# A change to a kernel

A Trainium2 kernel in raw Bass. Each change is traced through the code before it is run; then its result is given, and at the end why.

## The inputs

From the reference program:

~~~python
kernel_name = 'mk_hybrid_d1_jaxref_r8_9f1d19'
~~~

The reference program's inputs, by name, type and shape:

~~~text
L0_attn_a_x: float32 [4, 512, 256]
L0_attn_a_Wq: float32 [256, 256]
L0_attn_a_bq: float32 [256]
L0_attn_a_Wk: float32 [256, 256]
L0_attn_a_bk: float32 [256]
L0_attn_a_Wv: float32 [256, 256]
L0_attn_a_bv: float32 [256]
L0_attn_a_Wo: float32 [256, 256]
L0_attn_a_bo: float32 [256]
L0_attn_b_Wv: float32 [256, 256]
L0_attn_b_Wg: float32 [256, 256]
L0_attn_b_bg: float32 [256]
L0_attn_b_Wq: float32 [256, 256]
L0_attn_b_bq: float32 [256]
L0_attn_b_Wo: float32 [256, 256]
L0_ffn_W1: float32 [1024, 256]
L0_ffn_W2: float32 [256, 1024]
L0_ffn_W3: float32 [1024, 256]
~~~

## The kernel

This version passes the check below. Parts that the changes do not touch are left out, as marked.

~~~python
from contextlib import ExitStack
import concourse.bass as bass
from concourse import mybir
F32 = mybir.dt.float32
F32R = mybir.dt.float32r
ALU = mybir.AluOpType
ACT = mybir.ActivationFunctionType
AX = mybir.AxisListType
P = 128
BATCH, SEQ, D = 4, 512, 256
HEADS, HD = 16, 16
HID = 1024
TT = SEQ // P
KD = D // P
GROUPS = 4
GH = HEADS // GROUPS
# ... lines 17 to 28 stand in the diff
EPS = 1e-5
DECAY = 0.95
MSCALE = float((1.0 - DECAY) ** 0.5)
QI, KI = 0, 1
def build(nc, x, wq, wk, wv, wo, bqk_d, bv, bo, mv_, mg, mq, bgq_d, mo, w1, w2, w3, ident_d, had_d, out):
    ctx = ExitStack()
    with ctx:
        def sb(name, shape, dt=F32):
            return ctx.enter_context(nc.sbuf_tensor(name, shape, dt))
        def sem(name):
            return ctx.enter_context(nc.semaphore(name))
        X = sb("X", [P, BATCH * TT, D])
# ... lines 41 to 44 left out
        ring = sb("ring", [P, GROUPS, 2, GH, SEQ], F32R)
        PR = sb("PR", [P, 8, SEQ])
# ... lines 47 to 51 left out
        OT = sb("OT", [P, SEQ // 32, 32])
        OTn = sb("OTn", [P, SEQ // 32, 32])
        AOf = sb("AOf", [P, SEQ])
        AOh = sb("AOh", [P, GROUPS, SEQ], F32R)
        AOl = sb("AOl", [P, GROUPS, SEQ], F32R)
        WAh = sb("WAh", [P, 3, KD, D], F32R)
        WAl = sb("WAl", [P, 3, KD, D], F32R)
        WOh = sb("WOh", [P, GROUPS, D], F32R)
        WOl = sb("WOl", [P, GROUPS, D], F32R)
        bqk = sb("bqk", [P, 4])
        bgq = sb("bgq", [P, 4])
        bvt = sb("bvt", [P, D])
# ... lines 64 to 70 stand in the diff
        bst = sb("bst", [P, BATCH * TT, 6])
        mom = sb("mom", [P, BATCH * TT, 2])
        veps = sb("veps", [P, BATCH * TT])
# ... lines 74 to 79 left out
        PS = ctx.enter_context(nc.psum_tensor("PS", [P, 8, SEQ], F32))
        OB, MB = PS[:, 6, :], PS[:, 7, :]
        qscr = nc.dram_tensor("qk_scratch", [BATCH, 2, 2, 2, HD, HEADS // 2, SEQ], F32, kind="Internal").ap()
        mscr = nc.dram_tensor("max_scratch", [GROUPS, 2 * GH * TT, P // 32, 32], F32, kind="Internal").ap()
        wscr = nc.dram_tensor("weight_scratch", [4, P, KD * HID], F32, kind="Internal").ap()
        W_UP, W_LIN, W_DOWN, W_MEM = range(4)
        def parts(slot):
            v = ring[:, slot, :, :, :].rearrange("p a h n -> p a (h n)")
            return v[:, 0, :], v[:, 1, :]
        def quarter(slot, i):
            return tuple(v[:, i * SEQ:(i + 1) * SEQ] for v in parts(slot))
        x_in = [sem(f"x_in{b}") for b in range(BATCH)]
# ... lines 92 to 99 stand in the diff
                             "x_lo"))
        qk_ready, qk_f, qk_hi, qk_lo, v_ready, v_copied, vp_ready, bo_added = (
            sem(n) for n in ("qk_ready", "qk_f", "qk_hi", "qk_lo", "v_ready", "v_copied", "vp_ready", "bo_added"))
        scr_out = [sem("scr_out0"), sem("scr_out1")]
        ring_in = [sem(f"ring_in{g}") for g in range(GROUPS)]
        s1_ready, max_done, mh_done, ml_done, mt_ready, mscr_out = (
            sem(n) for n in ("s1_ready", "max_done", "mh_done", "ml_done", "mt_ready", "mscr_out"))
        mrow_in = [sem(f"mrow_in{g}") for g in range(GROUPS)]
        st_ready, exp_done, av_done, ot_done, rec_done, otn_done, aof_ready, aoh_done, aol_done, wo_ready, x_done = (
            sem(n) for n in ("st_ready", "exp_done", "av_done", "ot_done", "rec_done", "otn_done", "aof_ready",
                             "aoh_done", "aol_done", "wo_ready", "x_done"))
        scr_w = [sem(f"scr_w{g}") for g in range(4)]
        w_in = [sem(f"w_in{g}") for g in range(4)]
        lhi_done, llo_done, mem_hi, mem_lo = (sem(n) for n in ("lhi_done", "llo_done", "mem_hi", "mem_lo"))
        g_ready, u_ready, sg_done, hf_done, hh_done, hl_done, y_ready = (
            sem(n) for n in ("g_ready", "u_ready", "sg_done", "hf_done", "hh_done", "hl_done", "y_ready"))
        bg_ready, bq_ready, bv_ready, bsg_done, bsq_done, bst2_done, scan_done, load_done, lh_done, ll_done = (
            sem(n) for n in ("bg_ready", "bq_ready", "bv_ready", "bsg_done", "bsq_done", "bst2_done", "scan_done",
                             "load_done", "lh_done", "ll_done"))
        out_done = sem("out_done")
        def windows(eng, slot, tail):
            for k in range(TURN):
                slot(0, k, True, False)
            with eng.Fori(0, BATCH - 1) as b:
                for k in range(TURN, SLOTS):
                    slot(b, k, False, False)
                for k in range(TURN):
                    slot(b + 1, k, False, False)
            for k in range(TURN, SLOTS):
                slot(BATCH - 1, k, False, True)
            tail(BATCH)
        block = ctx.enter_context(nc.Block())
        @block.sync
        def _(sp):
            xv = x.rearrange("b (t p) d -> b p t d", p=P)
            sp.dma_start(X[:, 0:TT, :], xv[0, :, :, :]).then_inc(x_in[0], DMA)
            for i, w in enumerate((wq, wk)):
                sp.dma_start(qf[:, i, :].rearrange("p (k n) -> p k n", k=KD),
                             w.rearrange("(k p) n -> p k n", p=P)).then_inc(wqk_in, DMA)
            sp.dma_start(xf[:, 0, :].rearrange("p (k n) -> p k n", k=KD),
                         wv.rearrange("(k p) n -> p k n", p=P)).then_inc(wv_in, DMA)
            sp.dma_start(ident[:, :], ident_d).then_inc(ident_in, DMA)
            sp.dma_start(bqk[:, :], bqk_d).then_inc(bias_in, DMA)
            sp.dma_start(PR[:, 0:4, :].rearrange("p a (u n) -> p (a u) n", n=D),
# ... lines 144 to 171 stand in the diff
                        if qk == QI:
                            src = qscr[b, qk, a, mt, :, h0:h0 + GH, :].rearrange("r h n -> r (h n)")
                            src = src.unsqueeze(0).broadcast_to([2, HD, GH * SEQ])
                        else:
                            src = qscr[b, qk, :, mt, :, h0:h0 + GH, :].rearrange("a r h n -> a r (h n)")
                        sp.dma_start(dst, src).then_inc(ring_in[g], DMA)
            def max_rows(b, g):
                sp.wait_ge(mt_ready, 4 * b + g + 1)
                sp.dma_start(mscr[g, :, :, :].rearrange("k c n -> c k n"), mT[:, :]).then_inc(mscr_out, DMA)
                sp.wait_ge(mscr_out, DMA * (4 * b + g + 1))
                sp.dma_start(ring[MROW:MROW + 2, g, QI, :, :].rearrange("p h n -> p (h n)").bitcast(F32),
                             mscr[g, :, :, :].rearrange("(a k) c n -> a (k c n)", a=2)).then_inc(mrow_in[g], DMA)
            def weights_in(w):
                sp.wait_ge(st_ready, SLOTS * (BATCH - 1) + 16 * (w + 1))
                sp.wait_ge(scr_w[w], (4 if w == W_MEM else 1) * DMA)
                sp.dma_start(parts(w)[1].bitcast(F32), wscr[w, :, :]).then_inc(w_in[w], DMA)
# ... lines 188 to 208 stand in the diff
                    sp.wait_ge(st_ready, SLOTS * b)
                    ring_load(b, 3)
                if i == 9 and not (last and g == 3):
                    max_rows(b + (g + 1) // GROUPS, (g + 1) % GROUPS)
                if not last:
# ... lines 214 to 223 stand in the diff
            for c in range(BATCH):
                sp.wait_ge(x_done, 2 * (BATCH + 2 * BATCH + c + 1))
                sp.dma_start(ov[c, :, :, :], X[:, c * TT:(c + 1) * TT, :]).then_inc(out_done, DMA)
            sp.wait_ge(out_done, DMA * BATCH)
        @block.tensor
        def _(pe):
            def mm(dst, lhsT, rhs, start, stop):
                return nc.tensor.matmul(dst, lhsT, rhs, start=start, stop=stop, skip_group_check=True)
            def split_mm(dst, pairs, start=True, stop=True):
                n = 3 * len(pairs)
                ops = [(l, r) for ll, lh, rl, rh in pairs for l, r in ((ll, rh), (lh, rl), (lh, rh))]
# ... lines 235 to 239 left out
                    last = nc.tensor.transpose(bank[:, t * P:(t + 1) * P], XNs[:, t, dt * P:(dt + 1) * P], ident[:, :])
                last.then_inc(lnT_ready, 1)
            def xt(par, kt):
# ... lines 243 to 249 stand in the diff
                    last = mm(bank, lhsT, xt(0, kt)[r], i == 0, i == 5)
                if part == 2:
                    last.then_inc(qk_ready, 1)
            def project_v(b, half, part, bank=MB):
                ops = [(t, kt, l, w) for t in range(2) for kt in range(KD) for l, w in ((0, WAh), (1, WAl), (1, WAh))]
                for i in range(4 * part, 4 * part + 4):
                    t, kt, l, w = ops[i]
# ... lines 257 to 261 left out
            def out_projection(b, half, part):
                ops = [(t, g, a, w) for t in range(2) for g in range(GROUPS)
                       for a, w in ((AOl, WOh), (AOh, WOl), (AOh, WOh))]
                for i in range(6 * part, 6 * part + 6):
                    t, g, a, w = ops[i]
                    tok = (2 * half + t) * P
# ... lines 268 to 284 stand in the diff
                if i == 0:
                    pe.wait_ge(mrow_in[g], DMA * (b + 1))
                if not (first and k < 2):
                    pe.wait_ge(exp_done, SLOTS * b + k - 1)
                mm(PS[:, k % 2, :], ring[0:MROW + 2, g, KI, j, kt * P:(kt + 1) * P], ring[0:MROW + 2, g, QI, j, :],
                   True, True).then_inc(st_ready, 1)
            def weigh_values(b, g, kt, first=False):
                s = 4 * b + g
                pe.wait_ge(exp_done, 16 * s + 4 * kt + 4)
                if kt == 0:
                    pe.wait_ge(vp_ready, s + 1)
                    if not first:
                        pe.wait_ge(ot_done, s)
                for j in range(GH):
                    last = mm(OB[32 * j:32 * j + 32, :], Vp[:, kt, GH * g + j, :], PR[:, (4 * kt + j) % 8, :],
                              kt == 0, kt == TT - 1)
                last.then_inc(av_done, 1)
            pe.wait_ge(ident_in, DMA)
            pe.wait_ge(xns_ready, 1)
# ... lines 304 to 310 stand in the diff
            pe.wait_ge(w2_in, 2 * DMA)
            pe.wait_ge(qk_f, 2)
            for n in range(FT // 2):
                last = mm(PS[:, n, :], had[:, :], PR[:, n, :], True, True)
            last.then_inc(had_ready, 1)
# ... lines 316 to 322 stand in the diff
                score_qk(0, kk, True)
            def slot(b, k, first, last):
                g, i = k // 16, k % 16
# ... lines 326 to 332 stand in the diff
                    if i > 2:
                        weigh_values(b, g, i // 4 - 1, first and g == 0)
                    elif g:
                        weigh_values(b, g - 1, TT - 1)
                    elif not first:
                        weigh_values(b - 1, GROUPS - 1, TT - 1)
                if not first and (OUT_PE[0] <= k < OUT_PE[0] + 4 or OUT_PE[1] <= k < OUT_PE[1] + 4):
                    if k == OUT_PE[0]:
                        pe.wait_ge(aol_done, 4 * b + 1)
                        pe.wait_ge(v_copied, 2 * b + 2)
                    half = int(k >= OUT_PE[1])
                    if k == OUT_PE[1]:
                        pe.wait_ge(x_done, 2 * b - 1)
                    out_projection(b - 1, half, k - OUT_PE[half])
                if k == LN_PE[0] + 6 * last:
                    pe.wait_ge(xns_ready, b + 2)
                    ln_transpose(b + 1, 0, MB)
                if k == LN_PE[1] + 6 * last:
                    pe.wait_ge(x_f, 2 * b + 3)
                    ln_transpose(b + 1, 1, MB)
# ... lines 353 to 359 stand in the diff
                            project_qk(b + 1, n, k - k0)
                    for half, k0 in enumerate(V_PE):
                        if k == k0 and half == 0:
                            pe.wait_ge(qk_f, 4 * b + 8)
                        elif k == k0:
                            pe.wait_ge(v_copied, 2 * b + 3)
                        if k0 <= k < k0 + 3:
                            project_v(b + 1, half, k - k0)
# ... lines 368 to 374 stand in the diff
                    for t in range(TT):
                        ts = slice(t * P, (t + 1) * P)
                        last = split_mm(PS[:, (7, 5)[t // 2], t % 2 * D:(t % 2 + 1) * D],
                                        [(AOl[:, g, ts], AOh[:, g, ts], WOl[:, g, :], WOh[:, g, :])],
                                        g == 0 and t % 2 == 0, g == GROUPS - 1)
                        if g == GROUPS - 1 and t % 2:
                            last.then_inc(wo_ready, 1)
            windows(pe, slot, tail)
            def ffn_chunk(p, n, f0, par, last):
                w1h, w1l = (v.rearrange("p (k n) -> p k n", k=KD) for v in parts(W_UP))
# ... lines 385 to 395 stand in the diff
                pe.wait_ge(x_lo, 2 * (n + BATCH + 1))
                for f in range(FT):
                    fs = slice(f * P, (f + 1) * P)
                    pe.wait_ge(hf_done, FT * f0 + f + 1)
# ... lines 400 to 414 stand in the diff
                pe.wait_ge(x_lo, 2 * (n + BATCH + 1))
                for m in range(KD):
                    if m:
                        pe.wait_ge(x_done, 2 * (n + BATCH))
# ... lines 419 to 427 left out
                for m in range(KD):
                    pe.wait_ge(ll_done, KD * c0 + m + 1)
                    for t in range(TT):
                        ts = slice(t * P, (t + 1) * P)
# ... lines 432 to 436 left out
            pe.wait_ge(llo_done, 3 * 4)
# ... lines 438 to 447 left out
        def _(act):
            def hi(dst, src, scale=1.0):
                return nc.scalar.activation(dst, src, ACT.Copy, scale=scale)
            def ln_evacuate(L, dt, bank, fresh=False):
                act.wait_ge(lnT_ready, 2 * L + dt + 1)
                if not fresh:
                    act.wait_ge(x_lo, 2 * L - 1 + dt)
                hi(xf[:, dt, :], bank).then_inc(x_f, 1)
            def ln_hi(L, dt, par):
                act.wait_ge(x_f, 2 * L + dt + 1)
                hi(xTh[:, par, dt, :], xf[:, dt, :]).then_inc(x_hi, 1)
# ... lines 459 to 463 left out
            def qk_split(b, n, fresh=False):
# ... lines 465 to 467 left out
                hi(qh[:, n % 2, :], qf[:, n % 2, :]).then_inc(qk_hi, 1)
            def v_evacuate(b, half, bank=MB, fresh=False):
# ... lines 470 to 472 left out
                hi(vst[:, 2 * half:2 * half + 2, :].rearrange("p t n -> p (t n)"), bank).then_inc(v_copied, 1)
            act.wait_ge(wqk_in, 2 * DMA)
            for i in range(2):
                hi(WAh[:, i, :, :].rearrange("p k n -> p (k n)"), qf[:, i, :]).then_inc(whi_done, 1)
            act.wait_ge(wv_in, DMA)
            hi(WAh[:, 2, :, :].rearrange("p k n -> p (k n)"), xf[:, 0, :]).then_inc(whi_done, 1)
            act.wait_ge(wlo_done, 3)
# ... lines 480 to 487 left out
            hi(WOh[:, :, :].rearrange("p g n -> p (g n)"), vst[:, :, :].rearrange("p t n -> p (t n)")).then_inc(whi_done, 1)
            act.wait_ge(had_ready, 1)
            for n in range(FT // 2):
                last = hi(PR[:, n, :], PS[:, n, :], 1.0 / HID ** 0.5)
            last.then_inc(had_copied, 1)
            act.wait_ge(wlo_done, 4)
# ... lines 494 to 504 stand in the diff
                if k % 4 == 0 and not (first and k < 8):
                    act.wait_ge(av_done, 16 * b + k // 4 - 1)
# ... lines 507 to 513 stand in the diff
                    if k == LN_PE[dt] + 6 * last:
                        ln_evacuate(b + 1, dt, MB)
                    if k == LN_PE[dt] + 6 * last + 1:
                        ln_hi(b + 1, dt, 0)
                if not last:
                    for n, k0 in enumerate(QK_PE):
                        if k == k0 + 2:
                            qk_evacuate(b + 1, n)
                        if k == k0 + 3:
# ... lines 523 to 531 stand in the diff
            windows(act, slot, tail)
            def ffn_chunk(n, f0, par, last):
                for f in range(FT):
# ... lines 535 to 541 stand in the diff
                            ln_hi(n + BATCH + 1, dt, 1 - par)
            def mem_chunk(n, par):
                c0 = n - BATCH
                for m in range(KD):
                    act.wait_ge(bg_ready, KD * c0 + m + 1)
                    nc.scalar.activation(PR[:, m, :], PS[:, 3 * m + 1, :], ACT.Sigmoid, bias=bgq[:, m:m + 1]).then_inc(bsg_done, 1)
                    act.wait_ge(bq_ready, KD * c0 + m + 1)
                    nc.scalar.activation(PR[:, 2 + m, :], PS[:, 3 * m + 2, :], ACT.Sigmoid, bias=bgq[:, 2 + m:3 + m]).then_inc(bsq_done, 1)
# ... lines 550 to 554 left out
                    hi(AOh[:, m, :], PR[:, 4 + m, :]).then_inc(lh_done, 1)
# ... lines 556 to 564 left out
        def _(dve):
            def pause():
                nc.vector.memset(spare[:, :], 0.0)
            def statistics(X0, n0, count, n):
                for t in range(count):
                    last = nc.vector.bn_stats(bst[:, n0 + t, :], X[:, X0 + t, :])
                last.then_inc(bst_done, 1)
                dve.wait_ge(bst_done, n)
                pause()
                for t in range(count):
                    last = nc.vector.bn_aggr(mom[:, n0 + t, :], bst[:, n0 + t, :])
                last.then_inc(mom_done, 1)
# ... lines 577 to 583 left out
            def lo(dst, src, h):
                return nc.vector.tensor_tensor(dst, src, h.bitcast(F32), ALU.subtract)
            nc.vector.memset(AOf[:, :], 1.0).then_inc(one_done, 1)
            nc.vector.memset(OTn[:, :, :], 0.0).then_inc(zero_done, 1)
            nc.vector.memset(decay[:, :], DECAY)
            dve.wait_ge(x_in[0], DMA)
            statistics(0, 0, TT, 1)
            for i in range(3):
                dve.wait_ge(whi_done, i + 1)
                raw = xf[:, 0, :] if i == 2 else qf[:, i, :]
                lo(WAl[:, i, :, :].rearrange("p k n -> p (k n)"), raw, WAh[:, i, :, :].rearrange("p k n -> p (k n)"))\
                    .then_inc(wlo_done, 1)
            dve.wait_ge(rstd_done, 1)
            normalise(0, 0, 0, True)
            for dt in range(KD):
                dve.wait_ge(x_hi, dt + 1)
                lo(xTl[:, 0, dt, :], xf[:, dt, :], xTh[:, 0, dt, :]).then_inc(x_lo, 1)
# ... lines 601 to 655 stand in the diff
                v = X[:, bass.ds(TT * b + 2 * half, 2), :].rearrange("p t n -> p (t n)")
                nc.vector.tensor_tensor(v, v, bank, ALU.add).then_inc(x_done, 1)
            def slot(b, k, first, last):
                g, i = k // 16, k % 16
# ... lines 660 to 687 stand in the diff
            windows(dve, slot, tail)
            def prepare(n, X0):
                statistics(X0, 0, TT, n + 4)
            def ffn_chunk(n, f0, c4, X0, last, split_mem=False):
                for f in range(FT):
                    dve.wait_ge(u_ready, FT * f0 + f + 1)
                    dve.wait_ge(sg_done, FT * f0 + f + 1)
# ... lines 695 to 701 stand in the diff
                        prepare(n, X0)
                    if f == 3 and not last:
                        dve.wait_ge(rstd_done, n + 4)
                        normalise(X0, 0, n + BATCH + 1)
                    if split_mem and f == 5:
                        dve.wait_ge(w_in[W_MEM], DMA)
                        h, raw = (v[:, bass.ds(n * SEQ, SEQ)] for v in parts(W_MEM))
                        nc.vector.tensor_copy(h, raw.bitcast(F32)).then_inc(mem_hi, 1)
                    if split_mem and f == 6:
                        dve.wait_ge(mem_hi, n + 1)
                        lo(raw, raw.bitcast(F32), h).then_inc(mem_lo, 1)
                add_output(n, c4, 4)
            def add_output(n, c4, bank):
                for half in range(2):
                    dve.wait_ge(y_ready, 2 * n + half + 1)
                    v = X[:, bass.ds(c4 + 2 * half, 2), :].rearrange("p t n -> p (t n)")
                    nc.vector.tensor_tensor(v, v, PS[:, bank + half, :], ALU.add).then_inc(x_done, 1)
            def mem_chunk(n, c4, X0):
                c0 = n - BATCH
                dve.wait_ge(x_done, 2 * (n + BATCH))
                pause()
                prepare(n, X0)
                for m in range(KD):
# ... lines 725 to 740 left out
                    lo(AOl[:, m, :], store, AOh[:, m, :]).then_inc(ll_done, 1)
# ... lines 742 to 753 left out
        def _(pool):
            def reciprocal_deviation(n0, count, n):
                pool.wait_ge(mom_done, n)
                nc.gpsimd.tensor_tensor(veps[:, n0:n0 + count], mom[:, n0:n0 + count, 1], eps[:, n0:n0 + count], ALU.add)\
                    .then_inc(veps_done, 1)
                pool.wait_ge(veps_done, n)
                nc.gpsimd.tensor_tensor(rstd[:, n0:n0 + count], veps[:, n0:n0 + count], mhalf[:, n0:n0 + count], ALU.pow)\
                    .then_inc(rstd_done, 1)
            def lo(dst, src, h):
                return nc.gpsimd.tensor_tensor(dst, src, h.bitcast(F32), ALU.subtract)
            def x_lo_part(L, dt, par):
                pool.wait_ge(x_hi, 2 * L + dt + 1)
                lo(xTl[:, par, dt, :], xf[:, dt, :], xTh[:, par, dt, :]).then_inc(x_lo, 1)
            def qk_lo_part(b, n):
                pool.wait_ge(qk_hi, 4 * b + n + 1)
                lo(ql[:, n % 2, :], qf[:, n % 2, :], qh[:, n % 2, :]).then_inc(qk_lo, 1)
            def place_values(b, g, fresh=False):
                pool.wait_ge(v_copied, 2 * b + 2)
                if not fresh:
                    pool.wait_ge(av_done, 16 * b + 4 * g - 12)
                cs = slice(g * GH * HD, (g + 1) * GH * HD)
                nc.gpsimd.tensor_tensor(Vp[:, :, GH * g:GH * (g + 1), 0:HD],
# ... lines 776 to 781 stand in the diff
            def add_bo(b):
                v = X[:, bass.ds(TT * b, TT), :]
                nc.gpsimd.tensor_tensor(v, v, bot[:, :].unsqueeze(1).broadcast_to([P, TT, D]), ALU.add).then_inc(bo_added, 1)
            nc.gpsimd.memset(mhalf[:, :], -0.5)
            nc.gpsimd.memset(eps[:, :], EPS).then_inc(pool_init, 1)
            nc.gpsimd.memset(Vp[:, :, :, HD:HD + 1], 1.0).then_inc(pool_init, 1)
# ... lines 788 to 826 stand in the diff
                    x_lo_part(n + BATCH + 1, dt, 1 - par)
            for n0 in (0, BATCH):
# ... lines 829 to 861 left out
~~~

## The check

Each version is built for the chip and then run in the instruction-level simulator with its race detector on. The run must end, and the outputs must be finite and agree with the reference within bounds. A version can fail by a data race, a semaphore race, a deadlock, NaN or inf, wrong values, a read of memory that it has not written, or a refusal by the build. The simulator fills memory that was never written with NaN and refuses most reads of bytes that still belong to an earlier tile. The race detector takes semaphore waits and drains, with what follows from them, as order. Queue order serves between TensorE's matmuls and transposes, except in the row-tile case below; on another engine it does not order a compute instruction's write after an earlier compute instruction's read, whatever the distance. It also counts as data races, when nothing orders them, two engines on one PSUM bank and 32-partition quadrant, reads included; two matmuls from different row tiles of one tiling mode into one bank and quadrant; and two Pool instructions in which different Q7 cores both read or both write the same 16 partitions, the cores being counted from each operand's start partition. A wait on an engine's compute instruction covers its earlier compute instructions. Most reads of SBUF or PSUM bytes last written under another tensor's name are refused, padding included.

## Change 1, to the kernel above

~~~diff
--- before.py
+++ after.py
@@ -17,12 +17,14 @@
 FT = HID // P
 SLOTS = GROUPS * TT * GH
 AHEAD = 24
-TURN = 18
-OUT_PE, OUT_ADD = (8, 13), (12, 17)
-LN_PE = (20, 22)
-QK_PE, QK_OUT, RING_IN = (25, 29, 33, 37), (29, 33, 37, 41), (34, 38, 49)
+TURN = 19
+OUT_PE, OUT_ADD = (9, 14), (13, 18)
+LN_PE = (21, 23)
+QK_PE, QK_OUT, RING_IN = (25, 29, 33, 37), (29, 33, 37, 41), (30, 34, 38, 49)
 V_PE, V_PLACE = (41, 45), (48, 49, 57)
-SPLIT_AT = (31, 33, 35, 37, 42, 44, 46, 48, 57, 59, 61, 63)
+SPLIT_AT = (41, 42, 43, 44, 46, 47, 48, 49, 57, 59, 61, 63)
+OUT_SLOT = 4
+LAG = 2
 QROWS = 4 * HD
 MROW = 96
 DMA = 16
@@ -64,7 +66,7 @@
         bot = sb("bot", [P, D])
         ident = sb("ident", [P, P])
         had = sb("had", [P, P])
-        mxr = sb("mxr", [P, GH * TT])
+        mxr = sb("mxr", [P, 2, GH * TT])
         ms = sb("ms", [P, 2, GH * TT])
         mT = sb("mT", [P, 32])
         rec = sb("rec", [P, SEQ // 32])
@@ -92,8 +94,9 @@
         wqk_in, wv_in, wo_in, bias_in, ident_in, const_in = (sem(n) for n in ("wqk_in", "wv_in", "wo_in", "bias_in",
                                                                           "ident_in", "const_in"))
         w2_in = sem("w2_in")
-        zero_done, one_done, pool_init, fill_in, whi_done, wlo_done, had_ready, had_copied, fly_done = (
-            sem(n) for n in ("zero_done", "one_done", "pool_init", "fill_in", "whi_done", "wlo_done", "had_ready",
+        fill_in = [sem(f"fill_in{g}") for g in range(GROUPS)]
+        zero_done, one_done, pool_init, whi_done, wlo_done, had_ready, had_copied, fly_done = (
+            sem(n) for n in ("zero_done", "one_done", "pool_init", "whi_done", "wlo_done", "had_ready",
                              "had_copied", "fly_done"))
         bst_done, mom_done, veps_done, rstd_done, xns_ready, lnT_ready, x_f, x_hi, x_lo = (
             sem(n) for n in ("bst_done", "mom_done", "veps_done", "rstd_done", "xns_ready", "lnT_ready", "x_f", "x_hi",
@@ -144,28 +147,29 @@
                          w2.rearrange("(f p) n -> p f n", p=P)).then_inc(w2_in, DMA)
             sp.dma_start(had[:, :], had_d).then_inc(w2_in, DMA)
             sp.dma_start(vst[:, :, :], wo.rearrange("g p n -> p g n")).then_inc(wo_in, DMA)
+            def constant_rows(g):
+                sp.dma_start(ring[QROWS:MROW, g, :, :, :].rearrange("p a h n -> p (a h) n").bitcast(F32),
+                             OTn[0:MROW - QROWS, :, :].rearrange("p a c -> p (a c)").unsqueeze(1)
+                             .broadcast_to([MROW - QROWS, 2 * GH, SEQ])).then_inc(fill_in[g], DMA)
+                sp.dma_start(ring[MROW:MROW + 2, g, KI, :, :].bitcast(F32),
+                             AOf[0:2, :].unsqueeze(1).broadcast_to([2, GH, SEQ])).then_inc(fill_in[g], DMA)
+            sp.wait_ge(zero_done, 1)
+            sp.wait_ge(one_done, 1)
+            constant_rows(0)
+            for b in range(1, BATCH):
+                sp.dma_start(X[:, b * TT:(b + 1) * TT, :], xv[b, :, :, :]).then_inc(x_in[b], DMA)
             sp.dma_start(bvt[:, :], bv.partition_broadcast(P)).then_inc(const_in, DMA)
             sp.dma_start(bot[:, :], bo.partition_broadcast(P)).then_inc(const_in, DMA)
             sp.dma_start(bgq[:, :], bgq_d).then_inc(const_in, DMA)
-            sp.wait_ge(zero_done, 1)
-            sp.dma_start(ring[QROWS:MROW, :, :, :, :].rearrange("p g a h n -> p (g a h) n").bitcast(F32),
-                         OTn[0:MROW - QROWS, :, :].rearrange("p a c -> p (a c)").unsqueeze(1)
-                         .broadcast_to([MROW - QROWS, GROUPS * 2 * GH, SEQ])).then_inc(fill_in, DMA)
-            sp.wait_ge(one_done, 1)
-            for g in range(GROUPS):
-                sp.dma_start(ring[MROW:MROW + 2, g, KI, :, :].bitcast(F32),
-                             AOf[0:2, :].unsqueeze(1).broadcast_to([2, GH, SEQ])).then_inc(fill_in, DMA)
-            for b in range(1, BATCH):
-                sp.dma_start(X[:, b * TT:(b + 1) * TT, :], xv[b, :, :, :]).then_inc(x_in[b], DMA)
             def scratch_out(b, n):
                 sp.wait_ge(qk_lo, 4 * b + n + 1)
                 mt, qk = n // 2, n % 2
                 for part, t in ((0, qh), (1, ql)):
                     sp.dma_start(qscr[b, qk, part, mt, :, :, :].rearrange("r h n -> (r h) n"),
                                  t[:, n % 2, :].bitcast(F32)).then_inc(scr_out[n % 2], DMA)
-            def ring_load(b, g):
+            def ring_load(b, g, only=None):
                 mt, h0 = g // 2, GH * (g % 2)
-                for qk in (QI, KI):
+                for qk in (QI, KI) if only is None else (only,):
                     sp.wait_ge(scr_out[qk], 2 * DMA * (2 * b + mt + 1))
                     for a in range(2):
                         dst = ring[32 * a:32 * a + 32, g, qk, :, :].rearrange("p h n -> p (h n)").bitcast(F32)
@@ -188,21 +192,25 @@
             def layout(w, j, k, src):
                 sp.dma_start(wscr[w, :, j * SEQ:(j + k) * SEQ].rearrange("p (k n) -> p k n", k=KD),
                              src.rearrange("(k p) n -> p k n", p=P)).then_inc(scr_w[w], DMA)
-            for n in range(2):
-                scratch_out(0, n)
-            ring_load(0, 0)
+            scratch_out(0, 0)
+            ring_load(0, 0, QI)
+            scratch_out(0, 1)
+            ring_load(0, 0, KI)
+            constant_rows(1)
             ring_load(0, 1)
             for n in range(2, 4):
                 scratch_out(0, n)
+            constant_rows(2)
             ring_load(0, 2)
+            constant_rows(3)
             ring_load(0, 3)
             sp.wait_ge(fly_done, 3)
             sp.dma_start(wscr[W_DOWN, :, :], PR[:, 4:8, :].rearrange("p a n -> p (a n)")).then_inc(scr_w[W_DOWN], DMA)
+            max_rows(0, 0)
             layout(W_UP, 0, 4, w1)
             layout(W_LIN, 0, 4, w3)
             for j, src in enumerate((mv_, mg, mq, mo)):
                 layout(W_MEM, j, 1, src)
-            max_rows(0, 0)
             def slot(b, k, first, last):
                 g, i = k // 16, k % 16
                 if k == 1 and not first:
@@ -214,10 +222,10 @@
                     if k in QK_OUT:
                         scratch_out(b + 1, QK_OUT.index(k))
                     if k in RING_IN:
-                        g1 = RING_IN.index(k)
+                        g1, qk = ((0, QI), (0, KI), (1, None), (2, None))[RING_IN.index(k)]
                         sp.wait_ge(st_ready, SLOTS * b + 16 * (g1 + 1))
-                        ring_load(b + 1, g1)
-                elif k in (18, 33, 49):
+                        ring_load(b + 1, g1, qk)
+                elif k in (19, 33, 49):
                     weights_in(g - 1)
             windows(sp, slot, lambda b: weights_in(W_MEM))
             ov = out.rearrange("b (t p) d -> b p t d", p=P)
@@ -243,7 +251,9 @@
                 return xTl[:, par, kt, :], xTh[:, par, kt, :]
             def project_qk(b, n, part, bank=MB):
                 w, m = n % 2, n // 2 * P
-                ops = [(lo, r, kt) for kt in range(KD) for lo, r in ((1, 1), (0, 0), (0, 1))]
+                ops = [(1, 1, 0), (1, 1, 1), (0, 1, 0), (0, 1, 1), (0, 0, 0), (0, 0, 1)]
+                if n == 0 and part == 2:
+                    pe.wait_ge(x_lo, 2 * (b + 1))
                 for i in (2 * part, 2 * part + 1):
                     lo, r, kt = ops[i]
                     lhsT = (WAl if lo else WAh)[:, w, kt, m:m + P]
@@ -268,17 +278,17 @@
                     last = mm(MB[:, t * D:(t + 1) * D], a[:, g, tok:tok + P], w[:, g, :], i % 12 == 0, i % 12 == 11)
                 if part == 3:
                     last.then_inc(wo_ready, 1)
-            def score_qk(b, kk, fresh=False):
+            def score_qk(b, kk, fresh=False, first=False):
                 g, i = kk // 16, kk % 16
-                j, t, pair = i // TT, i % TT, kk // 2 % 2
+                j, t = i // TT, i % TT
                 if i == 0:
                     pe.wait_ge(ring_in[g], 4 * DMA * (b + 1))
-                if kk % 2 == 0 and not (fresh and kk < 4):
-                    pe.wait_ge(max_done, 32 * b + kk // 2 - 1)
-                last = mm(PS[:, 2 + 2 * pair + t % 2, :], ring[0:MROW, g, QI, j, t * P:(t + 1) * P],
-                          ring[0:MROW, g, KI, j, :], True, True)
-                if kk % 2:
-                    last.then_inc(s1_ready, 1)
+                    if fresh or first:
+                        pe.wait_ge(fill_in[g], 2 * DMA)
+                if not (fresh and kk < 4):
+                    pe.wait_ge(max_done, SLOTS * b + kk - 3)
+                mm(PS[:, 2 + kk % 4, :], ring[0:MROW, g, QI, j, t * P:(t + 1) * P], ring[0:MROW, g, KI, j, :],
+                   True, True).then_inc(s1_ready, 1)
             def score_kq(b, k, first):
                 g, i = k // 16, k % 16
                 kt, j = i // GH, i % GH
@@ -304,7 +314,7 @@
             for dt in range(KD):
                 ln_transpose(0, dt, PS[:, dt, :])
             pe.wait_ge(wlo_done, 3)
-            pe.wait_ge(x_lo, 2)
+            pe.wait_ge(x_hi, 2)
             for n in range(4):
                 for part in range(3):
                     project_qk(0, n, part, PS[:, 2 + n, :])
@@ -316,7 +326,6 @@
             for half in range(2):
                 for part in range(3):
                     project_v(0, half, part, PS[:, 6 + half, :])
-            pe.wait_ge(fill_in, (1 + GROUPS) * DMA)
             pe.wait_ge(had_copied, 1)
             pe.wait_ge(v_copied, 2)
             for kk in range(AHEAD):
@@ -326,7 +335,7 @@
                 score_kq(b, k, first)
                 kk = k + AHEAD
                 if kk < SLOTS:
-                    score_qk(b, kk)
+                    score_qk(b, kk, False, first)
                 elif not last:
                     score_qk(b + 1, kk - SLOTS)
                 if i % 4 == 2:
@@ -353,7 +362,7 @@
                 if not last:
                     for n, k0 in enumerate(QK_PE):
                         if k == k0 and n == 0:
-                            pe.wait_ge(x_lo, 2 * b + 4)
+                            pe.wait_ge(x_hi, 2 * b + 4)
                         elif k == k0:
                             pe.wait_ge(qk_f, 4 * b + 4 + n)
                         if k0 <= k < k0 + 3:
@@ -368,7 +377,7 @@
             def tail(b):
                 weigh_values(b - 1, GROUPS - 1, TT - 1)
                 pe.wait_ge(x_f, 2 * b + 2)
-                pe.wait_ge(max_done, 8 * GROUPS * b)
+                pe.wait_ge(max_done, SLOTS * b)
                 for g in range(GROUPS):
                     if g in (0, GROUPS - 1):
                         pe.wait_ge(aol_done, 4 * b + (g > 0))
@@ -385,11 +394,13 @@
                 w3h, w3l = (v.rearrange("p (k n) -> p k n", k=KD) for v in parts(W_LIN))
                 w2h, w2l = (v.rearrange("p (f n) -> p f n", f=FT) for v in parts(W_DOWN))
                 def down(f):
+                    if f == 0:
+                        pe.wait_ge(x_done, 2 * (n + BATCH))
                     pe.wait_ge(hl_done, FT * f0 + f + 1)
                     for t in range(TT):
                         ts = slice(t * P, (t + 1) * P)
                         last_ = split_mm(PS[:, 4 + t // 2, t % 2 * D:(t % 2 + 1) * D],
-                                         [(AOl[:, f % 2, ts], AOh[:, f % 2, ts], w2l[:, f, :], w2h[:, f, :])],
+                                         [(AOl[:, f % 4, ts], AOh[:, f % 4, ts], w2l[:, f, :], w2h[:, f, :])],
                                          f == 0 and t % 2 == 0, f == FT - 1)
                         if f == FT - 1 and t % 2:
                             last_.then_inc(y_ready, 1)
@@ -400,15 +411,14 @@
                     for bank, wl, wh, ready in ((f % 2, w1l, w1h, g_ready), (2 + f % 2, w3l, w3h, u_ready)):
                         split_mm(PS[:, bank, :], [(wl[:, k, fs], wh[:, k, fs]) + xt(par, k) for k in range(KD)])\
                             .then_inc(ready, 1)
-                    if f == 1:
-                        pe.wait_ge(x_done, 2 * (n + BATCH))
-                    if f:
-                        down(f - 1)
+                    if f >= LAG:
+                        down(f - LAG)
                     if f == 4 and not last:
                         pe.wait_ge(xns_ready, n + BATCH + 2)
                         ln_transpose(n + 1, 0, PS[:, 6, :])
                         ln_transpose(n + 1, 1, PS[:, 7, :])
-                down(FT - 1)
+                for f in range(FT - LAG, FT):
+                    down(f)
             def mem_chunk(n, par):
                 wh, wl = (v.rearrange("p (w k n) -> p w k n", w=4, k=KD) for v in parts(W_MEM))
                 c0 = n - BATCH
@@ -494,11 +504,6 @@
             for half in range(2):
                 v_evacuate(0, half, PS[:, 6 + half, :], True)
             act.wait_ge(fly_done, 3)
-            def w_hi(w, i):
-                if i == 0:
-                    act.wait_ge(w_in[w], DMA)
-                h, raw = quarter(w, i)
-                hi(h, raw.bitcast(F32)).then_inc(lhi_done, 1)
             def slot(b, k, first, last):
                 g, i = k // 16, k % 16
                 act.wait_ge(st_ready, SLOTS * b + k + 1)
@@ -507,7 +512,7 @@
                 if k == 4 and first:
                     act.wait_ge(scr_w[W_DOWN], DMA)
                 nc.scalar.activation(PR[:, k % 8, :], PS[:, k % 2, :], ACT.Exp, scale=HD ** -0.5).then_inc(exp_done, 1)
-                if i == 6 and not (first and g == 0):
+                if i == OUT_SLOT + 4 and not (first and g == 0):
                     act.wait_ge(aof_ready, 4 * b + g)
                     hi(AOh[:, (g - 1) % GROUPS, :], AOf[:, :]).then_inc(aoh_done, 1)
                 for dt in range(KD):
@@ -523,9 +528,6 @@
                             qk_split(b + 1, n)
                     if k - 2 in V_PE:
                         v_evacuate(b + 1, V_PE.index(k - 2))
-                elif k in SPLIT_AT:
-                    n = SPLIT_AT.index(k)
-                    w_hi(n // 4, n % 4)
             def tail(b):
                 act.wait_ge(aof_ready, 4 * b)
                 hi(AOh[:, GROUPS - 1, :], AOf[:, :]).then_inc(aoh_done, 1)
@@ -535,7 +537,7 @@
                     act.wait_ge(g_ready, FT * f0 + f + 1)
                     nc.scalar.activation(PR[:, f % 2, :], PS[:, f % 2, :], ACT.Silu).then_inc(sg_done, 1)
                     act.wait_ge(hf_done, FT * f0 + f + 3)
-                    hi(AOh[:, f % 2, :], PR[:, 2 + f % 2, :]).then_inc(hh_done, 1)
+                    hi(AOh[:, f % 4, :], PR[:, 2 + f % 2, :]).then_inc(hh_done, 1)
                     if f == 5 and not last:
                         for dt in range(KD):
                             ln_evacuate(n + BATCH + 1, dt, PS[:, 6 + dt, :])
@@ -601,55 +603,55 @@
             for n in range(4):
                 dve.wait_ge(qk_hi, n + 1)
                 lo(ql[:, n % 2, :], qf[:, n % 2, :], qh[:, n % 2, :]).then_inc(qk_lo, 1)
+            for b in range(1, BATCH):
+                dve.wait_ge(x_in[b], DMA)
+            statistics(TT, TT, (BATCH - 1) * TT, 2)
             dve.wait_ge(whi_done, 4)
             lo(WOl[:, :, :].rearrange("p g n -> p (g n)"), vst[:, :, :].rearrange("p t n -> p (t n)"),
                WOh[:, :, :].rearrange("p g n -> p (g n)")).then_inc(wlo_done, 1)
-            dve.wait_ge(had_copied, 1)
-            for st in range(3):
-                r = 1 << st
-                src, dst = (PR[:, 4 * h:4 * h + 4, :].rearrange("p a n -> p (a n)")
-                            .rearrange("p (m u r) -> p m u r", u=2, r=r * D) for h in (st % 2, 1 - st % 2))
-                if st:
-                    dve.wait_ge(fly_done, st)
-                nc.vector.tensor_tensor(dst[:, :, 0, :], src[:, :, 0, :], src[:, :, 1, :], ALU.add)
-                nc.vector.tensor_tensor(dst[:, :, 1, :], src[:, :, 0, :], src[:, :, 1, :], ALU.subtract).then_inc(fly_done, 1)
-            for b in range(1, BATCH):
-                dve.wait_ge(x_in[b], DMA)
-            statistics(TT, TT, (BATCH - 1) * TT, 2)
             def row_max(b, kk):
-                g, i = kk // 16, kk % 16
-                dve.wait_ge(s1_ready, 32 * b + kk // 2 + 1)
-                pair = kk // 2 % 2
-                nc.vector.tensor_reduce(mxr[:, i - 1:i + 1], PS[:, 2 + 2 * pair:4 + 2 * pair, :], AX.X, ALU.max)\
+                dve.wait_ge(s1_ready, SLOTS * b + kk + 1)
+                nc.vector.tensor_reduce(mxr[:, kk // 16 % 2, kk % 16:kk % 16 + 1], PS[:, 2 + kk % 4, :], AX.X, ALU.max)\
                     .then_inc(max_done, 1)
-                if i == 15:
-                    s = 4 * b + g
-                    dve.wait_ge(max_done, 8 * s + 8)
-                    nc.vector.tensor_scalar(ms[:, 0, :].bitcast(F32R), mxr[:, :], -1.0, None, ALU.mult).then_inc(mh_done, 1)
-                    dve.wait_ge(mh_done, s + 1)
-                    nc.vector.scalar_tensor_tensor(ms[:, 1, :], mxr[:, :], -1.0, ms[:, 0, :], ALU.mult, ALU.subtract)\
-                        .then_inc(ml_done, 1)
-                    dve.wait_ge(ml_done, s + 1)
+            def split_max(b, g, fresh=False):
+                s, m = 4 * b + g, mxr[:, g % 2, :]
+                dve.wait_ge(max_done, 16 * s + 16)
+                nc.vector.tensor_scalar(ms[:, 0, :].bitcast(F32R), m, -1.0, None, ALU.mult).then_inc(mh_done, 1)
+                dve.wait_ge(mh_done, s + 1)
+                nc.vector.scalar_tensor_tensor(ms[:, 1, :], m, -1.0, ms[:, 0, :], ALU.mult, ALU.subtract)\
+                    .then_inc(ml_done, 1)
             def transpose_max(s, first=False):
+                dve.wait_ge(ml_done, s + 1)
                 if not first:
                     dve.wait_ge(mscr_out, DMA * s)
                 nc.vector.transpose(mT[:, :], ms[:, :, :].rearrange("p a k -> p (a k)")).then_inc(mt_ready, 1)
-            for kk in range(1, AHEAD, 2):
-                row_max(0, kk)
-                if kk == 15:
-                    transpose_max(0, True)
-            def outputs(s, first=False):
-                dve.wait_ge(av_done, 4 * s)
-                nc.vector.transpose(OT[:, :, :].rearrange("p a c -> p (a c)"), OB).then_inc(ot_done, 1)
-                dve.wait_ge(ot_done, s)
-                nc.vector.reciprocal(rec[:, :], OT[:, :, HD]).then_inc(rec_done, 1)
-                dve.wait_ge(rec_done, s)
-                nc.vector.tensor_tensor(OTn[:, :, 0:HD], OT[:, :, 0:HD],
-                                        rec[:, :].unsqueeze(2).broadcast_to([P, SEQ // 32, HD]), ALU.mult)\
-                    .then_inc(otn_done, 1)
-                dve.wait_ge(otn_done, s)
-                dve.wait_ge(aol_done, s)
-                nc.vector.transpose(AOf[:, :], OTn[:, :, :].rearrange("p a c -> p (a c)")).then_inc(aof_ready, 1)
+            def maxima(b, kk, fresh=False):
+                row_max(b, kk)
+                if kk % 16 == 15:
+                    split_max(b, kk // 16)
+                if kk % 16 == 0 and not (fresh and kk == 0):
+                    transpose_max(4 * b + kk // 16 - 1, fresh and kk == 16)
+            for kk in range(AHEAD):
+                maxima(0, kk, True)
+            def outputs(s, step):
+                if step == 0:
+                    dve.wait_ge(av_done, 4 * s)
+                    nc.vector.transpose(OT[:, :, :].rearrange("p a c -> p (a c)"), OB).then_inc(ot_done, 1)
+                elif step == 1:
+                    dve.wait_ge(ot_done, s)
+                    nc.vector.reciprocal(rec[:, :], OT[:, :, HD]).then_inc(rec_done, 1)
+                elif step == 2:
+                    dve.wait_ge(otn_done, s)
+                    dve.wait_ge(aol_done, s)
+                    nc.vector.transpose(AOf[:, :], OTn[:, :, :].rearrange("p a c -> p (a c)")).then_inc(aof_ready, 1)
+            def w_split(w, i):
+                if i == 0:
+                    dve.wait_ge(w_in[w], DMA)
+                h, raw = quarter(w, i)
+                nc.vector.tensor_copy(h, raw.bitcast(F32)).then_inc(lhi_done, 1)
+                if w == W_DOWN:
+                    dve.wait_ge(lhi_done, 4 * w + i + 1)
+                    lo(raw, raw.bitcast(F32), h).then_inc(llo_done, 1)
             def add_attention(b, half, bank=MB):
                 dve.wait_ge(wo_ready, 2 * b + half + 1)
                 dve.wait_ge(bo_added, b + 1)
@@ -660,28 +662,30 @@
                 kk = k + AHEAD
                 if k in OUT_ADD and not first:
                     add_attention(b - 1, OUT_ADD.index(k))
-                if k % 2:
-                    if kk < SLOTS:
-                        row_max(b, kk)
-                        if kk % 16 == 15:
-                            transpose_max(4 * b + kk // 16)
-                    elif not last:
-                        row_max(b + 1, kk - SLOTS)
-                        if kk % 16 == 15:
-                            transpose_max(4 * b + kk // 16)
-                if i == 4 and not (first and g == 0):
-                    outputs(4 * b + g)
-                if k == 18:
+                if kk < SLOTS:
+                    maxima(b, kk)
+                elif not last:
+                    maxima(b + 1, kk - SLOTS)
+                elif kk == SLOTS:
+                    transpose_max(4 * b + 3)
+                if OUT_SLOT <= i < OUT_SLOT + 4 and not (first and g == 0):
+                    if first and i == OUT_SLOT + 2:
+                        dve.wait_ge(fill_in[GROUPS - 1], 2 * DMA)
+                    outputs(4 * b + g, (0, 1, None, 2)[i - OUT_SLOT])
+                if k == 19:
                     if last:
                         dve.wait_ge(x_done, 2 * b)
                         statistics(0, 0, TT, 3)
                     else:
                         normalise(TT * (b + 1), TT * (b + 1), b + 1)
-                if k == 23 and last:
+                if last and k in SPLIT_AT:
+                    w_split(*divmod(SPLIT_AT.index(k), 4))
+                if k == 24 and last:
                     dve.wait_ge(rstd_done, 3)
                     normalise(0, 0, BATCH)
             def tail(b):
-                outputs(4 * b)
+                for step in range(3):
+                    outputs(4 * b, step)
                 for half in range(2):
                     add_attention(b - 1, half, PS[:, (7, 5)[half], :])
             dve.wait_ge(rstd_done, 2)
@@ -695,7 +699,7 @@
                     nc.vector.tensor_tensor(PR[:, 2 + f % 2, :], PR[:, f % 2, :], PS[:, 2 + f % 2, :], ALU.mult)\
                         .then_inc(hf_done, 1)
                     dve.wait_ge(hh_done, FT * f0 + f + 1)
-                    lo(AOl[:, f % 2, :], PR[:, 2 + f % 2, :], AOh[:, f % 2, :]).then_inc(hl_done, 1)
+                    lo(AOl[:, f % 4, :], PR[:, 2 + f % 2, :], AOh[:, f % 4, :]).then_inc(hl_done, 1)
                     if f == 1 and not last:
                         dve.wait_ge(x_done, 2 * (n + BATCH))
                         pause()
@@ -776,6 +780,11 @@
                                         vst[:, :, cs].rearrange("p t (h c) -> p t h c", c=HD),
                                         bvt[:, cs].rearrange("p (h c) -> p h c", c=HD).unsqueeze(1)
                                         .broadcast_to([P, TT, GH, HD]), ALU.add).then_inc(vp_ready, 1)
+            def divide(s):
+                pool.wait_ge(rec_done, s)
+                nc.gpsimd.tensor_tensor(OTn[:, :, 0:HD], OT[:, :, 0:HD],
+                                        rec[:, :].unsqueeze(2).broadcast_to([P, SEQ // 32, HD]), ALU.mult)\
+                    .then_inc(otn_done, 1)
             def output_lo(s, g):
                 pool.wait_ge(aoh_done, s)
                 lo(AOl[:, g, :], AOf[:, :], AOh[:, g, :]).then_inc(aol_done, 1)
@@ -788,39 +797,56 @@
             nc.gpsimd.memset(Vp[:, :, :, HD + 1:], 0.0).then_inc(hf_done, 2)
             pool.wait_ge(pool_init, 2)
             reciprocal_deviation(0, TT, 1)
+            reciprocal_deviation(TT, (BATCH - 1) * TT, 2)
+            pool.wait_ge(had_copied, 1)
+            for st in range(3):
+                r = 1 << st
+                src, dst = (PR[:, 4 * h:4 * h + 4, :].rearrange("p a n -> p (a n)")
+                            .rearrange("p (m u r) -> p m u r", u=2, r=r * D) for h in (st % 2, 1 - st % 2))
+                if st:
+                    pool.wait_ge(fly_done, st)
+                nc.gpsimd.tensor_tensor(dst[:, :, 0, :], src[:, :, 0, :], src[:, :, 1, :], ALU.add)
+                nc.gpsimd.tensor_tensor(dst[:, :, 1, :], src[:, :, 0, :], src[:, :, 1, :], ALU.subtract).then_inc(fly_done, 1)
             pool.wait_ge(const_in, 3 * DMA)
             for g in range(GROUPS):
                 place_values(0, g, True)
             pool.wait_ge(xns_ready, 1)
-            reciprocal_deviation(TT, (BATCH - 1) * TT, 2)
             add_bo(0)
             def slot(b, k, first, last):
-                if k == 7 and not first:
+                g, i = k // 16, k % 16
+                if i == OUT_SLOT + 1 and not (first and g == 0):
+                    if first:
+                        pool.wait_ge(fill_in[GROUPS - 1], 2 * DMA)
+                    divide(4 * b + g)
+                if k == OUT_SLOT + 4 and not first:
                     output_lo(4 * b, GROUPS - 1)
                 if k == 9 and not first:
                     place_values(b, GROUPS - 1)
-                if k == 18 and not last:
+                if k == 19 and not last:
                     pool.wait_ge(xns_ready, b + 2)
                     add_bo(b + 1)
-                if k == 18 and last:
+                if k == 19 and last:
                     reciprocal_deviation(0, TT, 3)
                 for dt in range(KD):
                     if k == LN_PE[dt] + 6 * last + 1:
                         x_lo_part(b + 1, dt, 0)
-                if k in (24, 40, 56):
+                if k > 16 and i == OUT_SLOT + 4:
                     output_lo(4 * b + k // 16, k // 16 - 1)
                 if not last:
                     if k - 3 in QK_PE:
                         qk_lo_part(b + 1, QK_PE.index(k - 3))
                     if k in V_PLACE:
                         place_values(b + 1, V_PLACE.index(k))
-                elif k in SPLIT_AT:
+                elif k in SPLIT_AT[:8]:
                     n = SPLIT_AT.index(k)
                     pool.wait_ge(lhi_done, n + 1)
                     h, raw = quarter(n // 4, n % 4)
                     lo(raw, raw.bitcast(F32), h).then_inc(llo_done, 1)
             nc.gpsimd.memset(credit[:, :], 0.0).then_inc(aol_done, 1)
-            windows(pool, slot, lambda b: output_lo(4 * b, GROUPS - 1))
+            def tail(b):
+                divide(4 * b)
+                output_lo(4 * b, GROUPS - 1)
+            windows(pool, slot, tail)
             def prepare(n, par):
                 reciprocal_deviation(0, TT, n + 4)
                 for dt in range(KD):
~~~

### Trace

1. The hunks, in order.
- Constants: TURN 18→19, OUT/LN slots up by one, RING_IN gains a fourth entry, SPLIT_AT rewritten, OUT_SLOT=4, LAG=2.
- `mxr` becomes [P,2,16].
- `fill_in` becomes four semaphores.
- SP prologue: `constant_rows(g)` replaces one big fill and four row fills of `ring`, sourced from `OTn` and `AOf`. `ring_load` gains `only`. `max_rows(0,0)` comes earlier.
- SP slot: group 0 is loaded as QI at 30 and KI at 34; the weights slot 18→19.
- PE: `project_qk` operand order and its x_lo wait; `score_qk` uses banks 2+kk%4 with s1_ready/max_done per score and the new `fill_in[g]` wait; the global fill wait is removed; the tail max_done count; FFN `down` lags by two with AOh/AOl f%4.
- ACT: `w_hi` is removed; hi of AOf moves to i==8; f%4.
- DVE: statistics earlier, fly stages removed, maxima reorganised, outputs in steps, `w_split`.
- Pool: fly stages, `divide`, slot shifts, SPLIT_AT[:8], tail.

2. `project_qk`. The six pairs are still (1,1),(0,1),(0,0) for kt 0 and 1. Parts 0 and 1 use `xt(...)[1]`, the high half, covered by `x_hi`. Part 2 uses the low half, and for n=0 it waits `x_lo >= 2*(b+1)`; for batch b+1 that is 2b+4, the old value. Start and stop remain at i 0 and 5. Closed.

3. `score_qk` banks. Score kk overwrites the bank of kk-4, so kk-3 maxima must be done. The wait is `SLOTS * b + kk - 3`. kk=4 needs 1; kk=0 of b=1 needs 61, which covers score 60. The DVE waits `s1_ready >= SLOTS*b+kk+1`. The tail needs SLOTS*b = 256 in all. Closed.

4. `mxr` and `ms`, written again on the DVE. Group g+2 writes `mxr[:, g%2, :]` after `transpose_max` waited `ml_done >= s+1`, which covers both readers. Is `ms` rewritten by `split_max(s+1)` while `transpose_max(s)` reads it? Take s=0. The rewrite follows `s1_ready` of kk=31, issued by PE in slot 7, after score_kq(0) waited `mrow_in[0]`, which follows `mt_ready` 1. Closed. For the last batch, `kk == SLOTS` at k=40 transposes group 3, and SP asks for it at k=41.

5. FFN lag. AOh[f%4] is rewritten at f+4. ACT waits `g_ready` of f+4, which PE issues after iteration f+3 and so after `down(f+1)`; the read by down(f) is past. PR[2+f%2] is written at f+2 after DVE's own `lo(f)` read. DVE waits `hh_done` f+1 first, ACT issued that after waiting `hf_done` f+1, and that DVE instruction comes after `lo(f)`, so the read is covered. Closed.

6. Who waits on each `fill_in[g]`? The writes are `ring[QROWS:MROW, g, ...]` (partitions 64 to 95) and `ring[MROW:MROW + 2, g, KI, ...]`, two DMAs raising `fill_in[g]` to 32. PE reads `ring[0:MROW, g, ...]` in score_qk and `ring[0:MROW + 2, g, ...]` in score_kq. The guard is `if fresh or first: pe.wait_ge(fill_in[g], 2 * DMA)`, reached only at i==0, so at kk = 0, 16, 32, 48.

7. The values of `fresh` and `first` at those four. The prologue runs kk 0 to 23 with fresh True, so fill_in[0] is waited at kk=0 and fill_in[1] at kk=16. For kk=32, k = 32-24 = 8, and `slot(0, k, True, False)` covers k below TURN=19; first is True and fill_in[2] is waited. For kk=48, k=24. That slot comes from `with eng.Fori(0, BATCH - 1) as b: for k in range(TURN, SLOTS): slot(b, k, False, False)`, so first is False even on the b=0 trip. `score_qk(b, 48, False, False)` does not wait on fill_in[3].

8. Does another wait cover fill_in[3]? Pool has `if first: pool.wait_ge(fill_in[GROUPS - 1], 2 * DMA)` under `i == OUT_SLOT + 1 and not (first and g == 0)`. With first True, k is at most 18, so g=1 allows only i up to 2; i==5 occurs only at k=5, g=0, which the guard excludes. The branch never runs. DVE's `if first and i == OUT_SLOT + 2` needs i==6 with g at least 1, so k=22; it never runs either. The old `pe.wait_ge(fill_in, (1 + GROUPS) * DMA)` is removed. SP never waits on fill_in. A left-out line cannot wait on the new list, since those lines are unchanged and the old name was one semaphore.

9. Could `ring_in[3] >= 4*DMA` supply the order? `constant_rows(3)` is issued just before `ring_load(0, 3)` on SP, but the four loads are other DMAs on another semaphore. The Trainium skill's DMA page says that two DMAs through the same queue are not ordered in their writes, and that the completion semaphore of the first is what a reader has. Data descriptors carry no barrier among themselves. Its strongly ordered increment concerns one SDMA engine's earlier writes; the 32-partition fill, the two-partition row fill and the loads need not use the same engines. The check also names only semaphore waits and drains, with what follows from them, as order. SP's waits between them are on scr_out, which does not depend on the fill. So at kk=48 in slot 24 PE reads ring partitions 64 to 95 of group 3 with no wait on `fill_in[3]` before it, and score_kq at k=48 reads rows 96 and 97 of KI likewise.

10. The sources of that fill. `constant_rows(3)` reads `OTn[0:32]` and `AOf[0:2]`. `divide(1)` at k=21 rewrites OTn on Pool after only `rec_done` 1, and DVE rewrites AOf at k=23. Groups 0 to 2 are covered, because PE waited on their fills by slot 8 and av_done at slot 18 carries that through rec_done. Group 3 is not covered in this way: PE has not waited on its fill by then.

11. Weighing. In simulated time the fill probably lands well before slot 21, so values would be right and no NaN need arise. The wait on `fill_in[3]` is missing on every schedule, though, and the race detector looks at edges. Banks, counts and the lag close. No waiting cycle turned up in the places traced, and the new operands look legal (Pool works only on SBUF here). The forecast is a data race between the group 3 constant-row DMAs and either the Pool/DVE rewrites of OTn and AOf or PE's reads of ring.

Verdict before the run: it fails with a data race (chance of passing: 8 in 100).

### Result

The version failed with a semaphore race.

~~~text
SemaphoreRace: The program ends on core 0 but no engine of the core is ordered after these semaphore increments. Wait for each on core 0 before the program ends (a plain Pool drain also waits for Pool's own DMAs):
  semaphore $114 fill_in3: SP (I-106) (incremented it to 32)
~~~

## Trying a fix

Steps 7, 8 and 10 found it: `fill_in3`, raised to 32 by SP (I-106), has no waiter because `first` is False at k=24, 21 and 22. The patch takes it that PE needs that wait before reading; Pool and DVE need it before rewriting `OTn` and `AOf`, so all three guards change.

~~~diff
--- before.py
+++ after.py
@@ -284,5 +284,5 @@
                 if i == 0:
                     pe.wait_ge(ring_in[g], 4 * DMA * (b + 1))
-                    if fresh or first:
+                    if fresh or first or g == GROUPS - 1:
                         pe.wait_ge(fill_in[g], 2 * DMA)
                 if not (fresh and kk < 4):
@@ -670,5 +670,5 @@
                     transpose_max(4 * b + 3)
                 if OUT_SLOT <= i < OUT_SLOT + 4 and not (first and g == 0):
-                    if first and i == OUT_SLOT + 2:
+                    if g == 1 and i == OUT_SLOT + 2:
                         dve.wait_ge(fill_in[GROUPS - 1], 2 * DMA)
                     outputs(4 * b + g, (0, 1, None, 2)[i - OUT_SLOT])
@@ -816,5 +816,5 @@
                 g, i = k // 16, k % 16
                 if i == OUT_SLOT + 1 and not (first and g == 0):
-                    if first:
+                    if g == 1:
                         pool.wait_ge(fill_in[GROUPS - 1], 2 * DMA)
                     divide(4 * b + g)
~~~

PE now waits for 32 before score 48, Pool before `divide(1)` at k=21 and DVE before the `AOf` rewrite at k=23. Later trips repeat a wait that already holds. SP issues `constant_rows(3)` in its prologue, before anything that depends on slot 21, so no cycle is added. The remaining risk is a second race that this message hid, perhaps in a left-out line; the counts traced otherwise close. Chance of passing: 83 in 100.

The patched version passed the check.

The pass confirms that group 3's fill is now waited on; the patched version was not run on a chip. The patch cures the fault and keeps the per-group fills. DVE's rewrite of `AOf` already follows Pool's new wait through `otn_done`, and the message asks only that some engine be ordered after the increment, so "PE needs that wait before reading; Pool and DVE need it" asks more waits than needed, though harmless ones. No run tested the hunks alone.

## Why change 1 failed

The check's rule decides: when the program ends, some engine must be ordered after every DMA's semaphore increment. Before the change, `pe.wait_ge(fill_in, (1 + GROUPS) * DMA)` stood ahead of every score. The message names only the end of the program; the Trainium skill's DMA page makes the completion semaphore the order to rely on. Whether the rows would really be late on a chip was not run.

The trace in hindsight. Steps 6 to 8 found the unwaited semaphore. One error is in step 11, which forecast data races only: "The forecast is a data race between the group 3 constant-row DMAs and either the Pool/DVE rewrites of OTn and AOf or PE's reads of ring." It was assumed that an increment without any waiter matters only through the memory it guards. The check lists a semaphore race beside a data race, and steps 7 and 8 already pointed to one. The message names no data race for the pairs of steps 9 and 10. The patched version orders them.

To carry over. When one global wait is split into per-group waits under a first-trip flag, work out for each group the slot and the flag's value there. A DMA's increment that no engine is ordered after when the program ends is itself a semaphore race under this check, besides any data it left unordered.
